# A change to a kernel

A Trainium2 kernel in raw Bass. Each change is traced through the code before it is run; then its result is given, and at the end why.

## The inputs

From the reference program:

~~~python
kernel_name = 'mk_conv_preact_d2_conv_nchw64_2e1203'
~~~

The reference program's inputs, by name, type and shape:

~~~text
x: float32 [8, 64, 256, 256]
L0_conv_weights1: float32 [64, 64, 32, 32]
L0_conv_weights2: float32 [64, 64, 32, 32]
L1_conv_Wq: float32 [64, 64]
L1_conv_bq: float32 [64]
L1_conv_Wk: float32 [64, 64]
L1_conv_bk: float32 [64]
L1_conv_Wv: float32 [64, 64]
L1_conv_bv: float32 [64]
L1_conv_Wo: float32 [8, 64]
L1_conv_bo: float32 [8]
~~~

## The kernel

This version passes the check below. Parts that the changes do not touch are left out, as marked.

~~~python
from contextlib import ExitStack
import concourse.bass as bass
import numpy as np
from concourse import mybir
F32 = mybir.dt.float32
I32 = mybir.dt.int32
U32 = mybir.dt.uint32
ALU = mybir.AluOpType
ACT = mybir.ActivationFunctionType
AX = mybir.AxisListType
P = 128
B, C, H, W = 8, 64, 256, 256
MODES = 32
KH = 2 * MODES
R = 4
GP = 512
J = GP // P
GROUPS = H * W // GP
GROUP_BITS = GROUPS.bit_length() - 1
NG = J * R
SEG = GROUPS // 4
TURN = 8
RX = 8
RR = 4
RP = 4
EPS = 1e-5
CA = C + 1
QO = CA + 2 * R
LAST = TURN - 1
HELPED = NG - 2
EARLY = J - 1
SPREAD = TURN - 1
PIECES = 4
RW = 4
STEPS = 4
VG = 8
C_DR = 0
C_DC = C_DR + 2 * KH
C_DH = C_DC + 2 * MODES
C_DW = C_DH + 2 * P
C_ID = C_DW + W
C_GX = C_ID + P
C_GY = C_GX + NG
C_GM = C_GY + GROUPS + TURN
C_SUM = C_GM + P
C_END = C_SUM + 3 * C - 1
# ... lines 47 to 51 left out
    def weight(k, n):
        return np.where((k == 0) | (k == n - 1), 1.0, 2.0)
    def cosine(a, b, n):
        return np.cos(np.pi * ((a * b) % (2 * (n - 1))) / (n - 1))
# ... lines 56 to 75 left out
def batches(eng, body):
    body(0, 0)
    with eng.Fori(0, (B - 2) // 2) as i:
        body(2 * i + 1, 1)
        body(2 * i + 2, 0)
    body(B - 1, 1)
def slots(eng, body, first=False, last=False, count=SEG):
    turns = count // TURN
    lo, hi = (1 if first else 0), (turns - 1 if last else turns)
    if first:
        for u in range(TURN):
            body(u, u)
    with eng.Fori(lo, hi) as t:
        for u in range(TURN):
            body(TURN * t + u, u)
    if last:
        for u in range(TURN):
            body(TURN * (turns - 1) + u, u)
def uses(s, u, ring):
    return (s - u) // TURN * (TURN // ring) + u // ring + 1
def buffer_of(u):
    return RR if u == LAST else u % RR
def buffer_uses(G, u):
    v = buffer_of(u)
    turns = (G - u) // TURN
    return 2 * turns + u // RR + 1 if v < RR - 1 else turns + 1
def cut(i, piece=0, pieces=1):
    a, b = P * i // SPREAD, P * (i + 1) // SPREAD
    return a + (b - a) * piece // pieces
def units_of(s):
    m, t = divmod(s, SEG // 2)
    first = SEG // 2 * m
    if t < 2:
        return ()
    return (first + 2 * (t - 2), first + 2 * (t - 2) + 1) if t < 4 else (first + t,)
def loads_of(s):
    early = {0: (0, 1), 1: (2, 3), 2: (), 3: (4, 5), 4: (6,), 5: (7,),
             16: (18,), 17: (19,), 18: (), 19: (20, 21), 20: (22,), 21: (23,)}
    return early[s] if s in early else (s + 2,) if s + 2 < SEG else ()
def is_end(s):
    return isinstance(s, int) and s == SEG
def reached(s, lag):
    return not isinstance(s, int) or s >= lag
def value(eng, v):
    return v if isinstance(v, int) else eng.to_reg(v)
def at_least(eng, sem, value):
    if isinstance(value, int) and value <= 0:
        return
    eng.wait_ge(sem, value)
def spectral_conv_and_sampled_attention(nc, x, w1, w2, Wq, bq, Wk, bk, Wv, bv, Wo, bo, consts, out):
    ctx = ExitStack()
    with ctx:
        def sb(name, shape, dt=F32):
            return ctx.enter_context(nc.sbuf_tensor(name, shape, dt))
        def sem(name):
            return ctx.enter_context(nc.semaphore(name))
        def sems(name, n):
            return [sem(f"{name}{i}") for i in range(n)]
        x1 = nc.dram_tensor("x1", (B * GROUPS, C, GP), F32, kind="Internal").ap()
        tab = [nc.dram_tensor(f"x1_rows{i}", (H * W, C), F32, kind="Internal").ap() for i in range(2)]
# ... lines 136 to 151 left out
        wob = sb("wob", [2 * R, C + 1])
        woT = sb("woT", [C + 1, 2 * R])
        waug = sb("waug", [CA, 3 * C + 2 * R])
        norm = sb("norm", [C + 1, C + 1])
        wv = sb("wv", [CA, 2, C])
        qkT = sb("qkT", [C, 2 * CA])
        yT = sb("yT", [CA, GP])
        wqo = sb("wqo", [C + 1, 2, QO])
        xg = sb("xg", [C + 1, RX, GP])
        qs = sb("qs", [P, RR, J * CA])
        idx = sb("idx", [P, RR, NG], U32)
        pos = sb("pos", [P, 2, NG])
        posi = sb("posi", [P, 2, NG], I32)
        posr = sb("posr", [P, 2, NG])
        above = sb("above", [P, 2, NG])
        rows = sb("rows", [P, RR + 1, NG, CA])
        xe = sb("xe", [C + 1, GP])
        pose = sb("pose", [P, 2, 2])
        posei = sb("posei", [P, 2, 2], I32)
# ... lines 171 to 185 left out
        V = xd[0:MODES, :, :, :].rearrange("m a g f -> m (a g f)").rearrange("m (o h k) -> m o h k", o=C, h=2)
# ... lines 187 to 201 left out
        def bank(name):
            return ctx.enter_context(nc.psum_tensor(name, [P, 512], F32))
        ps_qo = [bank("ps_qo0"), bank("ps_qo1")]
        ps_y = bank("ps_y")
        ps_m = bank("ps_m")
        off_early = ps_qo[0][:, J * QO:J * QO + 2 * R]
        idx_early = ps_qo[1][0:2, J * QO:J * QO + P]
        ps_a = bank("ps_a")
        ps_b = [bank(f"ps_b{i}") for i in range(3)]
        PM_SUM, PM_GS, PM_MB, PM_W = 0, 4, 64, 128
        PM_QT = PM_W + 2 * C + 2 * R
        PM_QK = PM_QT + 2 * CA
        q = ps_a[:, 0:J * CA]
        attn = ps_a[:, J * CA:J * CA + NG]
        consts_loaded = sem("consts_loaded")
        weights_loaded = sem("weights_loaded")
        memsets_done = sem("memsets_done")
        w_transposed = sem("w_transposed")
        w_copied = sem("w_copied")
        xg_loaded = sems("xg_loaded", RX)
        qo_ready = sem("qo_ready")
        q_copied = sem("q_copied")
        pos_step = sem("pos_step")
        idx_ready = sem("idx_ready")
        gathered = [sems(f"gathered{u}_", 2) for u in range(RR + 1)]
        xe_loaded = sem("xe_loaded")
        early_step = sem("early_step")
        idxe_ready = sem("idxe_ready")
        idxt_ready = sem("idxt_ready")
        rows_from_sp = sem("rows_from_sp")
        rows_from_act = sem("rows_from_act")
        prod_done = sem("prod_done")
        score_ready = sem("score_ready")
        attn_ready = sem("attn_ready")
        q_staged = sem("q_staged")
        y_turned = sem("y_turned")
        y_kept = sem("y_kept")
        qk_ready = sem("qk_ready")
        qk_done = sem("qk_done")
        pv_done = sem("pv_done")
        y_summed = sem("y_summed")
        y_ready = sem("y_ready")
        out_ready = sem("out_ready")
        out_stored = sems("out_stored", RX)
# ... lines 246 to 277 left out
        STAT_STEPS = 11
        def lead(eng):
            eng.wait_ge(consts_loaded, 16)
        def table_complete(eng, b):
            stored = value(eng, 16 * (SEG // 2) * (b + 1))
            lead(eng)
            for k in range(2):
                eng.wait_ge(rows_stored[k], stored)
        def take_rows(eng, engine, which, landed, G, u, par, piece=0, pieces=1):
            if u == 0:
                return
            if piece == 0:
                ready, used = value(eng, (G - u) // TURN + 1), value(eng, G - u)
                lead(eng)
                eng.wait_ge(idxt_ready, ready)
                at_least(eng, pv_done, used)
            a, b = cut(u - 1, piece, pieces), cut(u - 1, piece + 1, pieces)
            _, picked = nc.values_load_multi_w_load_instructions(
                idxt[which:which + 1, a:b], engines=[engine], min_val=0, max_val=H * W - 1,
                skip_runtime_bounds_check_because="the positions are clamped to the image")
            for k, pixel in enumerate(picked):
                p = a + k
                eng.dma_start(rows[p:p + 1, RR, HELPED + which, 0:C], tab[par][bass.ds(pixel, 1), :]).then_inc(landed, 16)
        def load_weights(eng, n, k, halves):
            m, o = k // (SEG // 2), 4 * (k % (SEG // 2))
            used = value(eng, SEG * n + k - RW + 1)
            lead(eng)
            at_least(eng, mixed, used)
            for half in halves:
                eng.dma_start(wm[C * half:C * (half + 1), k % RW, :, :],
                              w_modes[half][:, o:o + 4, GP * m:GP * (m + 1)]).then_inc(wm_loaded[k % RW], 16)
        block = ctx.enter_context(nc.Block())
        @block.sync
        def _(sp):
# ... lines 312 to 317 left out
            def load_planes(n, s, u, again):
                k = 2 * SEG * n + SEG * again + s
                used, read = value(sp, k - RP + 1), value(sp, SEG * n + (SEG if again else s - RP + 1))
                lead(sp)
                at_least(sp, xa_used, used)
                at_least(sp, rowdct_done, read)
                sp.dma_start(xa[:, u % RP, :, :], x_planes[bass.ds(C * n + 2 * s, 2), :, :].rearrange("i p f -> p i f")
                             ).then_inc(xa_loaded[u % RP], 16)
            def load_mixing(n, s, halves=(0, 1)):
                for k in loads_of(s):
                    load_weights(sp, n, k, halves)
            def load_groups(n, s, u):
                at_least(sp, rows_ready, 2 * (SEG * n + s) - 2)
                sp.dma_start(xd[:, u % 2, 0:2, :],
                             x1[bass.ds(GROUPS * n + 4 * s, 4), :, :].rearrange("(i h) c f -> (h c) i f", h=2)
                             ).then_inc(xd_loaded[u % 2], 16)
            def x1_complete(n):
                for k in range(2):
                    sp.wait_ge(x1_stored[k], 16 * (SEG // 2) * (n + 1))
            def load_x1(G, u):
                at_least(sp, out_stored[u], 16 * (uses(G, u, RX) - 1))
                sp.dma_start(xg[0:C, u, :], x1[bass.ds(G, 1), :, :].rearrange("g c f -> c (g f)")
                             ).then_inc(xg_loaded[u], 16)
            def load_early(G):
                read = value(sp, G - TURN + 1)
                lead(sp)
                at_least(sp, qo_ready, read)
                sp.dma_start(xe[0:C, :], x1[bass.ds(G + LAST, 1), :, :].rearrange("g c f -> c (g f)")
                             ).then_inc(xe_loaded, 16)
            def store_out(G, u):
                ready = value(sp, G + 1)
                lead(sp)
                sp.wait_ge(out_ready, ready)
                b, s = G >> GROUP_BITS, G & (GROUPS - 1)
                if not isinstance(G, int):
                    b = b.with_bounds(max_val=B - 1)
                sp.dma_start(out_v[bass.ds(b, 1), :, bass.ds(s, 1), :].rearrange("b c s f -> c (b s f)"),
                             xg[0:C, u, :]).then_inc(out_stored[u], 16)
            def store_and_load(G, u, load=True):
                if not isinstance(G, int) or G >= 4:
                    store_out(G - 4, (u - 4) % TURN)
                if load:
                    load_x1(G + 2, (u + 2) % TURN)
                    if (u + 2) % TURN == 0:
                        load_early(G + 2)
# ... lines 363 to 370 left out
            slots(sp, lambda s, u: load_groups(0, s, u), first=True)
            def batch(b, par):
                n = b + 1
                G0 = GROUPS * b
                table_complete(sp, b)
                def help_gather(G, u):
                    take_rows(sp, mybir.EngineType.SP, 0, rows_from_sp, G, u, par)
                if isinstance(b, int) and b == B - 1:
                    def slot(s, u):
                        store_and_load(G0 + s, u, load=not (isinstance(s, int) and s >= GROUPS - 2))
                        help_gather(G0 + s, u)
                    slots(sp, slot, last=True, count=GROUPS)
                    return
                def slot_a(s, u):
                    store_and_load(G0 + s, u)
                    load_planes(n, s, u, 0)
                    help_gather(G0 + s, u)
                def slot_b(s, u):
                    store_and_load(G0 + SEG + s, u)
                    load_mixing(n, s)
                    help_gather(G0 + SEG + s, u)
                def slot_c(s, u):
                    store_and_load(G0 + 2 * SEG + s, u)
                    load_planes(n, s, u, 1)
                    help_gather(G0 + 2 * SEG + s, u)
                def slot_d(s, u):
                    store_and_load(G0 + 3 * SEG + s, u)
                    if isinstance(s, int) and s == 0:
                        x1_complete(n)
                    load_groups(n, s, u)
                    help_gather(G0 + 3 * SEG + s, u)
# ... lines 402 to 412 left out
        def _(pool):
            def gather(G, u, par):
                ready, used = value(pool, G + 1), value(pool, G - RR + 1)
                lead(pool)
                pool.wait_ge(idx_ready, ready)
                at_least(pool, pv_done, used)
                v = buffer_of(u)
                for k in range(HELPED if u == LAST else NG):
                    nc.gpsimd.indirect_dma_start(
                        out=rows[:, v, k, 0:C], out_offset=None, in_=tab[par],
                        in_offset=bass.IndirectOffsetOnAxis(ap=idx[:, u % RR, k:k + 1], axis=0),
                    ).then_inc(gathered[v][k * 2 // NG], 16)
            def batch(b, par):
                table_complete(pool, b)
                slots(pool, lambda s, u: gather(GROUPS * b + s, u, par),
                      first=isinstance(b, int) and b == 0, count=GROUPS)
            batches(pool, batch)
        @block.tensor
        def _(pe):
            mm_ = nc.tensor.matmul
            pe.wait_ge(consts_loaded, 16)
            def rowdct(n, s, u):
                k = SEG * n + s
                at_least(pe, t1_written, k - 1)
                at_least(pe, rows_copied, 2 * SEG * n)
                pe.wait_ge(xa_loaded[u % RP], 16 * (2 * SEG // RP * n + uses(s, u, RP)))
                T = ps_b[u % 2][:, 0:4 * KH].rearrange("w (v i k) -> w v i k", v=2, i=2)
                for v in range(2):
                    for i in range(2):
                        for j in range(2):
                            a = j * W + v * P
                            last = mm_(T[:, v, i, :], xa[:, u % RP, i, a:a + P], Dr[:, j, :], start=(j == 0), stop=(j == 1))
                last.then_inc(rowdct_done, 1)
# ... lines 446 to 464 left out
            def mix(n, k):
                scaled = value(pe, SEG * n + k + 1)
                lead(pe)
                pe.wait_ge(wm_scaled, scaled)
                m = k // (SEG // 2)
                for i in range(4):
                    o = 4 * (k % (SEG // 2)) + i
                    last = mm_(ps_b[1 + m][:, :], summing[:, C - 1 - o:3 * C - 1 - o], wm[:, k % RW, i, :],
                               start=(o == 0), stop=(o == C - 1))
                last.then_inc(mixed, 1)
            def modes_to_partitions(n):
# ... lines 476 to 478 left out
                for g in range(VG):
# ... lines 480 to 487 left out
                    last.then_inc(of_transposed, 1)
            def stage_b(n, s):
                if s % (SEG // 2) < 2:
                    coldct(n, 2 * (s // (SEG // 2)) + s % (SEG // 2))
                for k in units_of(s):
                    mix(n, k)
            def columns(n, s, u):
                k = SEG * n + s
                pe.wait_ge(v_staged, k + 1)
                at_least(pe, us_ready, k)
                mm_(ps_b[0][:, 0:W], Vs[:, :, :].rearrange("m i k -> m (i k)"), Dw, start=True, stop=True).then_inc(u_ready, 1)
            def planes(n, s, u):
                k = SEG * n + s
                pe.wait_ge(us_ready, k + 1)
                for i in range(2):
                    at_least(pe, x1_written, 2 * k - 1 + i)
                    h = slice(KH * i, KH * (i + 1))
                    for j in range(2):
                        last = mm_(ps_b[1 + i][:, W * j:W * (j + 1)], Dh[h, j, :], Us[h, u % 2, :], start=True, stop=True)
                    last.then_inc(plane_ready, 1)
            def stage_c(n, s, u):
                if not is_end(s):
                    columns(n, s, u)
                if reached(s, 1):
                    planes(n, s - 1, (u - 1) % TURN)
            def turn_rows(n, s, u):
                loaded = value(pe, 16 * (SEG // 2 * n + uses(s, u, 2)))
                lead(pe)
                pe.wait_ge(xd_loaded[u % 2], loaded)
                for half in range(2):
                    copied = value(pe, 2 * (SEG * n + s) + half - 1)
                    lead(pe)
                    at_least(pe, rows_copied, copied)
                    px = xd[:, u % 2, half, :].rearrange("c (p j) -> c j p", j=J)
                    for j in range(J):
                        last = nc.tensor.transpose(ps_b[half][:, P * j:P * (j + 1)], px[:, j, :], ident)
                    last.then_inc(rows_ready, 1)
            def statistic(f):
                pe.wait_ge(stat_step, STAT_STEPS * f + 5)
                for q in range(2):
                    last = mm_(ps_m[0:C, PM_SUM + q:PM_SUM + q + 1], st[:, C * q:C * (q + 1)], ones[:, 0:1],
                               start=True, stop=True)
                last.then_inc(sums_ready, 1)
                pe.wait_ge(stat_step, STAT_STEPS * f + 6)
                mm_(ps_m[:, PM_GS:PM_GS + 2], gmean, cs[:, :], start=True, stop=True).then_inc(sums_ready, 1)
            def spread_mean(n):
                pe.wait_ge(mean_spread, 2 * n + 1)
                mm_(ps_m[:, PM_MB:PM_MB + C], ones[0:C, :], meanc, start=True, stop=True).then_inc(mean_spread, 1)
            def normalised_weights(n):
                pe.wait_ge(norm_ready, 2 * (n + 1))
                mm_(ps_m[0:CA, PM_W:PM_QT], norm[:, :], waug[:, C:3 * C + 2 * R], start=True, stop=True)
                mm_(ps_m[0:C, PM_QT:PM_QT + CA], waug[:, 2 * C:3 * C], norm[:, :], start=True, stop=True)
                mm_(ps_m[0:C, PM_QT + CA:PM_QK], waug[:, 0:C], norm[:, :], start=True, stop=True).then_inc(wn_ready, 1)
                ready = value(pe, n + 1)
                lead(pe)
                pe.wait_ge(qk_ready, ready)
                mm_(ps_m[0:CA, PM_QK:PM_QK + CA], qkT[:, 0:CA], qkT[:, CA:2 * CA], start=True, stop=True)\
                    .then_inc(qk_done, 1)
            def front(G, u, par):
                at_least(pe, q_copied, G - 1)
                pe.wait_ge(xg_loaded[u], 16 * uses(G, u, RX))
                px = xg[:, u, :].rearrange("c (p j) -> c j p", j=J)
                for j in range(J):
                    last = mm_(ps_qo[u % 2][:, QO * j:QO * (j + 1)], px[:, j, :], wqo[:, par, :], start=True, stop=True)
                if u == 0:
                    loaded = value(pe, 2 * G + 16)
                    lead(pe)
                    pe.wait_ge(xe_loaded, loaded)
                    last = mm_(off_early, xe[:, :].rearrange("c (p j) -> c j p", j=J)[:, EARLY, :], wqo[:, par, CA:QO],
                               start=True, stop=True)
                if u == 1:
                    ready = value(pe, (G - 1) // TURN + 1)
                    lead(pe)
                    pe.wait_ge(idxe_ready, ready)
                    last = nc.tensor.transpose(idx_early, idxe[:, :], ident)
                last.then_inc(qo_ready, 1)
            def turn_sums(G):
                summed, written = value(pe, G + 1), value(pe, G)
                lead(pe)
                pe.wait_ge(y_summed, summed)
                at_least(pe, out_ready, written)
                for j in range(J):
                    last = nc.tensor.transpose(ps_y[0:CA, P * j:P * (j + 1)], ysum[:, j, :], ident)
                last.then_inc(y_turned, 1)
            def project(G, wpar):
                kept = value(pe, G + 1)
                lead(pe)
                pe.wait_ge(y_kept, kept)
                mm_(ps_y[0:C, :], wv[:, wpar, :], yT[:, :], start=True, stop=True).then_inc(y_ready, 1)
            slots(pe, lambda s, u: rowdct(0, s, u), first=True)
            pe.wait_ge(weights_loaded, 16 * 8)
# ... lines 579 to 593 left out
            statistic(1)
            normalised_weights(0)
            pe.wait_ge(wkvqo_ready, 3)
            front(0, 0, 0)
            slots(pe, lambda s, u: turn_rows(0, s, u), first=True)
            def batch(b, par):
                n = b + 1
                G0 = GROUPS * b
                first = isinstance(b, int) and b == 0
                def main(G, u, wpar=par, has_next=True, vpar=par):
                    if has_next:
                        front(G + 1, (u + 1) % TURN, wpar)
                    if not isinstance(G, int) or G >= 3:
                        project(G - 3, vpar)
                    if not isinstance(G, int) or G >= 2:
                        turn_sums(G - 2)
                if isinstance(b, int) and b == B - 1:
                    slots(pe, lambda s, u: main(G0 + s, u, has_next=not (isinstance(s, int) and s == GROUPS - 1),
                                                vpar=1 - par if isinstance(s, int) and s < 3 else par),
                          first=True, last=True, count=GROUPS)
                    return
                def slot_a(s, u):
                    main(G0 + s, u, vpar=1 - par if isinstance(s, int) and s < 3 else par)
                    rowdct(n, s, u)
                def slot_b(s, u):
                    main(G0 + SEG + s, u)
                    stage_b(n, s)
                def slot_c(s, u):
                    main(G0 + 2 * SEG + s, u)
                    stage_c(n, s, u)
                def slot_d(s, u):
                    main(G0 + 3 * SEG + s, u, 1 - par if isinstance(s, int) and s == SEG - 1 else par)
                    turn_rows(n, s, u)
                slots(pe, slot_a, first=True)
                statistic(2 * n)
                spread_mean(n)
                for s in range(SEG):
                    slot_b(s, s % TURN)
                modes_to_partitions(n)
                slots(pe, slot_c, first=True)
                stage_c(n, SEG, 0)
                statistic(2 * n + 1)
                normalised_weights(n)
# ... lines 637 to 647 left out
        def _(dve):
# ... lines 649 to 651 left out
            v_.memset(xe[C:C + 1, :], 1.0).then_inc(memsets_done, 1)
            v_.memset(rows[:, :, :, C:CA], 1.0).then_inc(memsets_done, 1)
            v_.memset(norm[C:C + 1, 0:C], 0.0).then_inc(memsets_done, 1)
            v_.memset(norm[C:C + 1, C:C + 1], 1.0).then_inc(memsets_done, 1)
# ... lines 656 to 661 left out
            def plane_statistics(n, s, phase, planes):
                for i in range(2):
                    last = v_.bn_stats(bn[:, bass.ds(2 * s + i, 1), :].rearrange("p c k -> p (c k)"), planes[:, i, :])
                    last.then_inc(bn_done, 1)
                return last
            def rowdct_statistics(n, s, u):
                dve.wait_ge(xa_loaded[u % RP], 16 * (2 * SEG // RP * n + uses(s, u, RP)))
                plane_statistics(n, s, 0, xa[:, u % RP, :, :])
                dve.wait_ge(bn_done, 4 * SEG * n + 2 * s + 2)
                dve.sem_inc(xa_used, 1)
            def scale_spectrum(n, t):
                dve.wait_ge(coldct_done, STEPS * n + t + 1)
                half = ps_b[0][:, GP // 2 * (t % 2):GP // 2 * (t % 2 + 1)]
                v_.tensor_scalar(half, half, rstd[:, 0:1], None, op0=ALU.mult).then_inc(xds_ready, 1)
            def scale_weights(n, k):
                dve.wait_ge(xds_ready, STEPS * n + 2 * (k // (SEG // 2)) + 2)
                dve.wait_ge(wm_loaded[k % RW], 32 * (SEG // RW * n + k // RW + 1))
                v_.tensor_tensor(wm[:, k % RW, :, :], wm[:, k % RW, :, :], ps_b[0][:, :].unsqueeze(1).broadcast_to([P, 4, GP]),
                                 op=ALU.mult).then_inc(wm_scaled, 1)
            def stage_b(n, s):
                if s % (SEG // 2) < 2:
                    scale_spectrum(n, 2 * (s // (SEG // 2)) + s % (SEG // 2))
                for k in units_of(s):
                    scale_weights(n, k)
            def add_planes(n, s, u):
                k = SEG * n + s
                dve.wait_ge(xa_loaded[u % RP], 16 * (2 * SEG // RP * n + SEG // RP + uses(s, u, RP)))
                at_least(dve, x1_stored[u % 2], 16 * (SEG // 2 * n + uses(s, u, 2) - 1))
                for i in range(2):
                    dve.wait_ge(plane_ready, 2 * k + 1 + i)
                    v_.tensor_tensor(x1o[:, u % 2, i, :], ps_b[1 + i][:, :], xa[:, u % RP, i, :], op=ALU.add)\
                        .then_inc(x1_written, 1)
                dve.wait_ge(x1_written, 2 * k + 2)
                dve.sem_inc(xa_used, 1)
                plane_statistics(n, s, 1, x1o[:, u % 2, :, :])
            def stage_c(n, s, u):
                if reached(s, 1):
                    add_planes(n, s - 1, (u - 1) % TURN)
            def keep_rows(n, s, u):
                at_least(dve, rows_stored[u % 2], 16 * (SEG // 2 * n + uses(s, u, 2) - 1))
                for half in range(2):
                    dve.wait_ge(rows_ready, 2 * (SEG * n + s) + half + 1)
                    v_.tensor_copy(xrows[:, u % 2, 2 * half:2 * half + 2, :].rearrange("p h (j c) -> p h j c", j=J),
                                   ps_b[half][:, :].rearrange("p (j h c) -> p h j c", j=J, h=2))\
                        .then_inc(rows_copied, 1)
            def statistic(n, phase):
                f = STAT_STEPS * (2 * n + phase)
                dve.wait_ge(bn_done, 2 * SEG * (2 * n + phase + 1))
                v_.tensor_tensor(msq[:, :, :], bnv[:, :, :, 1], bnv[:, :, :, 1], op=ALU.mult).then_inc(stat_step, 1)
                v_.tensor_tensor(st[:, 0:C], bnv[:, :, 0, 1], bnv[:, :, 1, 1], op=ALU.add).then_inc(stat_step, 1)
                v_.tensor_tensor(st[:, C:2 * C], bnv[:, :, 0, 2], bnv[:, :, 1, 2], op=ALU.add).then_inc(stat_step, 1)
                dve.wait_ge(stat_step, f + 3)
                v_.tensor_tensor(msqs[:, :], msq[:, :, 0], msq[:, :, 1], op=ALU.add).then_inc(stat_step, 1)
                dve.wait_ge(stat_step, f + 4)
                v_.scalar_tensor_tensor(out=st[:, C:2 * C], in0=msqs[:, :], scalar=float(GP // 2), in1=st[:, C:2 * C],
                                        op0=ALU.mult, op1=ALU.add).then_inc(stat_step, 1)
                dve.wait_ge(sums_ready, 2 * (2 * n + phase) + 1)
                v_.tensor_scalar(cs[:, 0:1], ps_m[0:C, PM_SUM:PM_SUM + 1], float(GP // 2), None, op0=ALU.mult)\
                    .then_inc(mean_raw, 1)
                v_.tensor_copy(cs[:, 1:2], ps_m[0:C, PM_SUM + 1:PM_SUM + 2]).then_inc(mean_raw, 1)
                dve.wait_ge(mean_raw, 2 * (2 * n + phase) + 2)
                dve.sem_inc(stat_step, 1)
                dve.wait_ge(sums_ready, 2 * (2 * n + phase) + 2)
                v_.tensor_copy(gs[:, :], ps_m[:, PM_GS:PM_GS + 2]).then_inc(stat_step, 1)
                dve.wait_ge(stat_step, f + 7)
                v_.tensor_tensor(mm[:, :], gs[:, 0:1], gs[:, 0:1], op=ALU.mult).then_inc(stat_step, 1)
                dve.wait_ge(stat_step, f + 8)
                v_.tensor_tensor(var[:, :], gs[:, 1:2], mm[:, :], op=ALU.subtract).then_inc(stat_step, 1)
                dve.wait_ge(stat_step, f + 9)
                v_.tensor_scalar(vare[:, :], var[:, :], 0.0, EPS, op0=ALU.max, op1=ALU.add).then_inc(stat_step, 1)
                dve.wait_ge(std_ready, 2 * n + phase + 1)
                v_.reciprocal(rstd[:, :], std[:, :]).then_inc(stat_step, 1)
                dve.wait_ge(stat_step, f + 11)
            def subtract_mean(n):
                v_.tensor_scalar(meanc, gmean[:, 0:C], cs[:, 0:1], None, op0=ALU.mult).then_inc(mean_spread, 1)
                dve.wait_ge(mean_spread, 2 * n + 2)
                dve.wait_ge(t1_written, SEG * (n + 1))
                for v in range(2):
                    v_.scalar_tensor_tensor(out=T1[:, v, 0, :], in0=ps_m[:, PM_MB:PM_MB + C], scalar=-2.0 * (H - 1),
                                            in1=T1[:, v, 0, :], op0=ALU.mult, op1=ALU.add).then_inc(t1_adjusted, 1)
            def normalisation(n):
                v_.tensor_scalar(norm[0:C, 0:C], ident[0:C, 0:C], rstd[0:C, 0:1], None, op0=ALU.mult)\
                    .then_inc(norm_ready, 1)
                v_.scalar_tensor_tensor(out=norm[0:C, C:C + 1], in0=gs[0:C, 0:1], scalar=-1.0, in1=rstd[0:C, :],
                                        op0=ALU.mult, op1=ALU.mult).then_inc(norm_ready, 1)
            def front(G, s, u):
                off = ps_qo[u % 2][:, 0:QO * J].rearrange("p (j q) -> p j q", j=J)[:, :, CA:QO]\
                    .rearrange("p j (r a) -> p j r a", a=2)
                px = pos[:, 0, :].rearrange("p (j r) -> p j r", j=J)
                py = pos[:, 1, :].rearrange("p (j r) -> p j r", j=J)
                dve.wait_ge(qo_ready, G + 1)
                v_.tensor_tensor(px, off[:, :, :, 0], gridx.rearrange("p (j r) -> p j r", j=J), op=ALU.add)\
                    .then_inc(pos_step, 1)
                v_.tensor_scalar(py, off[:, :, :, 1], gridy[:, bass.ds(s, 1)], None, op0=ALU.add).then_inc(pos_step, 1)
                dve.wait_ge(pos_step, 7 * G + 2)
                v_.tensor_scalar(pos[:, :, :], pos[:, :, :], 0.0, float(W - 1), op0=ALU.max, op1=ALU.min)\
                    .then_inc(pos_step, 1)
                dve.wait_ge(pos_step, 7 * G + 3)
                v_.tensor_copy(posi[:, :, :], pos[:, :, :]).then_inc(pos_step, 1)
                dve.wait_ge(pos_step, 7 * G + 4)
                v_.tensor_copy(posr[:, :, :], posi[:, :, :]).then_inc(pos_step, 1)
                dve.wait_ge(pos_step, 7 * G + 5)
                v_.tensor_tensor(above[:, :, :], posr[:, :, :], pos[:, :, :], op=ALU.is_gt).then_inc(pos_step, 1)
                dve.wait_ge(pos_step, 7 * G + 6)
                v_.tensor_tensor(posr[:, :, :], posr[:, :, :], above[:, :, :], op=ALU.subtract).then_inc(pos_step, 1)
                dve.wait_ge(pos_step, 7 * G + 7)
                v_.scalar_tensor_tensor(out=idx[:, u % RR, :], in0=posr[:, 1, :], scalar=float(W), in1=posr[:, 0, :],
                                        op0=ALU.mult, op1=ALU.add).then_inc(idx_ready, 1)
                if u == 0:
                    early_front(G, s)
            def early_front(G, s):
                off = off_early.rearrange("p (r a) -> p r a", a=2)[:, R - 2:R, :]
                done = 7 * (G // TURN)
                v_.tensor_tensor(pose[:, 0, :], off[:, :, 0], gridx[:, HELPED:NG], op=ALU.add).then_inc(early_step, 1)
                v_.tensor_scalar(pose[:, 1, :], off[:, :, 1], gridy[:, bass.ds(s + LAST, 1)], None, op0=ALU.add)\
                    .then_inc(early_step, 1)
                dve.wait_ge(early_step, done + 2)
                v_.tensor_scalar(pose[:, :, :], pose[:, :, :], 0.0, float(W - 1), op0=ALU.max, op1=ALU.min)\
                    .then_inc(early_step, 1)
                dve.wait_ge(early_step, done + 3)
                v_.tensor_copy(posei[:, :, :], pose[:, :, :]).then_inc(early_step, 1)
                dve.wait_ge(early_step, done + 4)
                v_.tensor_copy(poser[:, :, :], posei[:, :, :]).then_inc(early_step, 1)
                dve.wait_ge(early_step, done + 5)
                v_.tensor_tensor(abovee[:, :, :], poser[:, :, :], pose[:, :, :], op=ALU.is_gt).then_inc(early_step, 1)
                dve.wait_ge(early_step, done + 6)
                v_.tensor_tensor(poser[:, :, :], poser[:, :, :], abovee[:, :, :], op=ALU.subtract).then_inc(early_step, 1)
                dve.wait_ge(early_step, done + 7)
                v_.scalar_tensor_tensor(out=idxe[:, :], in0=poser[:, 1, :], scalar=float(W), in1=poser[:, 0, :],
                                        op0=ALU.mult, op1=ALU.add).then_inc(idxe_ready, 1)
            def attend(G, u):
                v = buffer_of(u)
                for k in range(2):
                    columns = (HELPED if u == LAST else NG) - NG // 2 if k else NG // 2
                    dve.wait_ge(gathered[v][k], 16 * columns * buffer_uses(G, u))
                if u == LAST:
                    dve.wait_ge(rows_from_sp, 16 * P * ((G - LAST) // TURN + 1))
                    dve.wait_ge(rows_from_act, 16 * P * ((G - LAST) // TURN + 1))
                dve.wait_ge(q_staged, G + 1)
                at_least(dve, y_summed, G)
                q_px = q.rearrange("p (j c) -> p j c", j=J).unsqueeze(2).broadcast_to([P, J, R, CA])
                v_.tensor_tensor(prod[:, :, :].rearrange("p (j r) c -> p j r c", j=J),
                                 rows[:, v, :, :].rearrange("p (j r) c -> p j r c", j=J), q_px, op=ALU.mult)\
                    .then_inc(prod_done, 1)
                dve.wait_ge(prod_done, G + 1)
                v_.tensor_reduce(score[:, :], prod[:, :, :], axis=AX.X, op=ALU.add).then_inc(score_ready, 1)
                dve.wait_ge(attn_ready, G + 1)
                v_.tensor_tensor(pv[:, :, :], rows[:, v, :, :],
                                 attn.unsqueeze(2).broadcast_to([P, NG, CA]), op=ALU.mult).then_inc(pv_done, 1)
                at_least(dve, y_turned, G)
                dve.wait_ge(pv_done, G + 1)
                v_.tensor_reduce(ysum[:, :, :], pv[:, :, :].rearrange("p (j r) c -> p j c r", j=J), axis=AX.X, op=ALU.add)\
                    .then_inc(y_summed, 1)
            def finish(G, u):
                dve.wait_ge(y_ready, G + 1)
                x1_px = xg[0:C, u, :].rearrange("c (p j) -> c j p", j=J)
                v_.tensor_tensor(x1_px, ps_y[0:C, :].rearrange("c (j p) -> c j p", j=J), x1_px, op=ALU.add)\
                    .then_inc(out_ready, 1)
# ... lines 820 to 827 left out
            normalisation(0)
            front(0, 0, 0)
            slots(dve, lambda s, u: keep_rows(0, s, u), first=True)
            def batch(b, par):
                n = b + 1
                G0 = GROUPS * b
                first = isinstance(b, int) and b == 0
                def main(s, u, prepare=None, has_next=True):
                    G = G0 + s
                    if has_next:
                        front(G + 1, s + 1, (u + 1) % TURN)
                    if not isinstance(G, int) or G >= 3:
                        finish(G - 3, (u - 3) % TURN)
                    if prepare:
                        prepare()
                    if not isinstance(G, int) or G >= 1:
                        attend(G - 1, (u - 1) % TURN)
                if isinstance(b, int) and b == B - 1:
                    slots(dve, lambda s, u: main(s, u, None, not (isinstance(s, int) and s == GROUPS - 1)),
                          last=True, count=GROUPS)
                    return
                def slot_a(s, u):
                    main(s, u, lambda: rowdct_statistics(n, s, u))
                def slot_b(s, u):
                    main(SEG + s, u, lambda: stage_b(n, s))
                def slot_c(s, u):
                    main(2 * SEG + s, u, lambda: stage_c(n, s, u))
# ... lines 855 to 870 left out
        def _(act):
            def copy(o, i):
                return nc.scalar.activation(o, i, ACT.Copy)
            def keep_rowdct(n, s, u, rows_piece=None):
                if rows_piece:
                    for i in range(PIECES - 1):
                        rows_piece(i)
                act.wait_ge(rowdct_done, SEG * n + s + 1)
                for i in range(2):
                    last = copy(T1[:, :, :, bass.ds(2 * s + i, 1)].rearrange("w v k c -> w v (k c)"),
                                ps_b[u % 2][:, 0:4 * KH].rearrange("w (v i k) -> w v i k", v=2, i=2)[:, :, i, :])
                last.then_inc(t1_written, 1)
            def modes_to_partitions(n):
                act.wait_ge(mixed, SEG * (n + 1))
                at_least(act, of_transposed, VG * n)
                for m in range(2):
                    copy(ofs[:, GP * m:GP * (m + 1)], ps_b[1 + m][:, :]).then_inc(ofs_ready, 1)
                for g in range(VG):
                    act.wait_ge(of_transposed, VG * n + g + 1)
                    a, b = MODES // VG * g, MODES // VG * (g + 1)
                    copy(V[:, :, :, a:b].rearrange("m o h k -> m k h o"),
                         ps_b[g % 3][0:MODES, :].rearrange("m (k h o) -> m k h o", k=MODES // VG, h=2)).then_inc(v_written, 1)
            def stage_channels(n, s, u):
                k = SEG * n + s
                act.wait_ge(memsets_done, 10)
                at_least(act, u_ready, k)
                for i in range(2):
                    last = copy(Vs[MODES * i:MODES * (i + 1), i, :],
                                V[:, bass.ds(2 * s + i, 1), :, :].rearrange("m o h k -> m (o h k)"))
                last.then_inc(v_staged, 1)
            def keep_columns(n, s, u):
                k = SEG * n + s
                act.wait_ge(u_ready, k + 1)
                at_least(act, plane_ready, 2 * (k - 1))
                copy(Us[:, u % 2, :], ps_b[0][:, 0:W]).then_inc(us_ready, 1)
            def store_x1(n, s, u):
                k = SEG * n + s
                act.wait_ge(x1_written, 2 * k + 2)
                act.dma_start(x1[bass.ds(GROUPS * n, GROUPS), bass.ds(2 * s, 2), :], x1o[:, u % 2, :, :])\
                    .then_inc(x1_stored[u % 2], 16)
            def stage_c(n, s, u, rows_piece=None):
                if not is_end(s):
                    stage_channels(n, s, u)
                if rows_piece:
                    rows_piece(0)
                if reached(s, 2):
                    store_x1(n, s - 2, (u - 2) % TURN)
                if rows_piece:
                    rows_piece(1)
                    rows_piece(2)
                if not is_end(s):
                    keep_columns(n, s, u)
                else:
                    store_x1(n, SEG - 1, TURN - 1)
            def before_c(n):
                act.wait_ge(v_written, VG * (n + 1))
                for k in range(2):
                    at_least(act, rows_stored[k], 16 * (SEG // 2) * n)
            def keep_rows(n, s, u, par, rows_piece=None):
                if rows_piece:
                    for i in range(PIECES - 1):
                        rows_piece(i)
                act.wait_ge(rows_copied, 2 * (SEG * n + s) + 2)
                act.dma_start(tab_v[par][bass.ds(4 * s, 4), :, :].rearrange("g p f -> p g f"), xrows[:, u % 2, :, :])\
                    .then_inc(rows_stored[u % 2], 16)
            def deviation(n, phase):
                act.wait_ge(stat_step, STAT_STEPS * (2 * n + phase) + 10)
                nc.scalar.activation(std[:, :], vare[:, :], ACT.Sqrt).then_inc(std_ready, 1)
            def keep_weights(n, par):
                act.wait_ge(wn_ready, n + 1)
                copy(wv[:, par, :], ps_m[0:CA, PM_W:PM_W + C]).then_inc(wkvqo_ready, 1)
                copy(wqo[:, par, CA:QO], ps_m[0:CA, PM_W + 2 * C:PM_QT]).then_inc(wkvqo_ready, 1)
                copy(qkT[:, :], ps_m[0:C, PM_QT:PM_QK]).then_inc(qk_ready, 1)
                act.wait_ge(qk_done, n + 1)
                copy(wqo[:, par, 0:CA], ps_m[0:CA, PM_QK:PM_QK + CA]).then_inc(wkvqo_ready, 1)
            def front(G, u):
                act.wait_ge(qo_ready, G + 1)
                act.wait_ge(pos_step, 7 * G + 2)
                if u == 0:
                    act.wait_ge(early_step, 7 * (G // TURN) + 2)
                if u == 1:
                    at_least(act, rows_from_sp, 16 * P * ((G - 1) // TURN))
                    at_least(act, rows_from_act, 16 * P * ((G - 1) // TURN))
                    copy(idxt[:, :], idx_early).then_inc(idxt_ready, 1)
                at_least(act, q_staged, G - RR + 1)
                copy(qs[:, u % RR, :].rearrange("p (j c) -> p j c", j=J),
                     ps_qo[u % 2][:, 0:QO * J].rearrange("p (j q) -> p j q", j=J)[:, :, 0:CA]).then_inc(q_copied, 1)
            def keep_sums(G):
                act.wait_ge(y_turned, G + 1)
                at_least(act, y_ready, G)
                copy(yT[:, :], ps_y[0:CA, :]).then_inc(y_kept, 1)
            def attend(G, u, rows_piece=None):
                act.wait_ge(q_copied, G + 1)
                at_least(act, pv_done, G)
                copy(q, qs[:, u % RR, :]).then_inc(q_staged, 1)
                if rows_piece:
                    rows_piece(PIECES - 1)
                act.wait_ge(score_ready, G + 1)
                nc.scalar.activation(attn, score[:, :], ACT.Sigmoid, scale=float(C) ** -0.5)\
                    .then_inc(attn_ready, 1)
            for k in range(RW):
                load_weights(act, 0, k, (1,))
            slots(act, lambda s, u: keep_rowdct(0, s, u), first=True)
            act.wait_ge(w_transposed, 1)
            copy(waug[:, 0:3 * C], ps_m[0:C + 1, 0:3 * C]).then_inc(w_copied, 1)
            copy(woT[:, :], ps_m[0:C + 1, 3 * C:3 * C + 2 * R]).then_inc(w_copied, 1)
            act.wait_ge(w_transposed, 2)
            copy(waug[:, 3 * C:3 * C + 2 * R], ps_m[0:C + 1, 256:256 + 2 * R]).then_inc(w_copied, 1)
            deviation(0, 0)
            for k in range(RW, SEG):
# ... lines 981 to 987 left out
            front(0, 0)
            slots(act, lambda s, u: keep_rows(0, s, u, 0), first=True)
            def batch(b, par):
                n = b + 1
                G0 = GROUPS * b
                first = isinstance(b, int) and b == 0
                def main(G, u, prepare=None, has_next=True):
                    def rows_piece(i):
                        take_rows(act, mybir.EngineType.Activation, 1, rows_from_act, G, u, par, i, PIECES)
                    if has_next:
                        front(G + 1, (u + 1) % TURN)
                    if prepare:
                        prepare(rows_piece)
                    else:
                        for i in range(PIECES - 1):
                            rows_piece(i)
                    if not isinstance(G, int) or G >= 2:
                        keep_sums(G - 2)
                    if not isinstance(G, int) or G >= 1:
                        attend(G - 1, (u - 1) % TURN, rows_piece)
                table_complete(act, b)
                if isinstance(b, int) and b == B - 1:
                    slots(act, lambda s, u: main(G0 + s, u, None, not (isinstance(s, int) and s == GROUPS - 1)),
                          last=True, count=GROUPS)
                    return
                def slot_a(s, u):
                    main(G0 + s, u, lambda rows_piece: keep_rowdct(n, s, u, rows_piece))
                def slot_b(s, u):
                    main(G0 + SEG + s, u)
                def slot_c(s, u):
                    main(G0 + 2 * SEG + s, u, lambda rows_piece: stage_c(n, s, u, rows_piece))
                def slot_d(s, u):
                    main(G0 + 3 * SEG + s, u, lambda rows_piece: keep_rows(n, s, u, 1 - par, rows_piece))
# ... lines 1021 to 1034 left out
_INS = ["x", "L0_conv_weights1", "L0_conv_weights2", "L1_conv_Wq", "L1_conv_bq", "L1_conv_Wk", "L1_conv_bk",
        "L1_conv_Wv", "L1_conv_bv", "L1_conv_Wo", "L1_conv_bo"]
def kernel(**inputs):
# ... lines 1038 to 1044 left out
    for name, a in named:
        arrays[f"in_{name}"] = a
        args.append(nc.dram_tensor(f"in_{name}", a.shape, _mybir.dt.from_np(a.dtype), kind="ExternalInput").ap())
    args.append(nc.dram_tensor("out_x", (B, C, H, W), _mybir.dt.float32, kind="ExternalOutput").ap())
# ... lines 1049 to 1052 left out
~~~

## The check

Each version is built for the chip and then run in the instruction-level simulator with its race detector on. The run must end, and the outputs must be finite and agree with the reference within bounds. A version can fail by a data race, a semaphore race, a deadlock, NaN or inf, wrong values, a read of memory that it has not written, or a refusal by the build. The simulator fills memory that was never written with NaN and refuses most reads of bytes that still belong to an earlier tile. The race detector takes semaphore waits and drains, with what follows from them, as order. Queue order serves between TensorE's matmuls and transposes, except in the row-tile case below; on another engine it does not order a compute instruction's write after an earlier compute instruction's read, whatever the distance. It also counts as data races, when nothing orders them, two engines on one PSUM bank and 32-partition quadrant, reads included; two matmuls from different row tiles of one tiling mode into one bank and quadrant; and two Pool instructions in which different Q7 cores both read or both write the same 16 partitions, the cores being counted from each operand's start partition. A wait on an engine's compute instruction covers its earlier compute instructions. Most reads of SBUF or PSUM bytes last written under another tensor's name are refused, padding included.

## Change 1, to the kernel above

~~~diff
--- before.py
+++ after.py
@@ -158,7 +158,6 @@
         yT = sb("yT", [CA, GP])
         wqo = sb("wqo", [C + 1, 2, QO])
         xg = sb("xg", [C + 1, RX, GP])
-        qs = sb("qs", [P, RR, J * CA])
         idx = sb("idx", [P, RR, NG], U32)
         pos = sb("pos", [P, 2, NG])
         posi = sb("posi", [P, 2, NG], I32)
@@ -211,8 +210,7 @@
         PM_SUM, PM_GS, PM_MB, PM_W = 0, 4, 64, 128
         PM_QT = PM_W + 2 * C + 2 * R
         PM_QK = PM_QT + 2 * CA
-        q = ps_a[:, 0:J * CA]
-        attn = ps_a[:, J * CA:J * CA + NG]
+        attn = ps_a[:, 0:NG]
         consts_loaded = sem("consts_loaded")
         weights_loaded = sem("weights_loaded")
         memsets_done = sem("memsets_done")
@@ -220,7 +218,6 @@
         w_copied = sem("w_copied")
         xg_loaded = sems("xg_loaded", RX)
         qo_ready = sem("qo_ready")
-        q_copied = sem("q_copied")
         pos_step = sem("pos_step")
         idx_ready = sem("idx_ready")
         gathered = [sems(f"gathered{u}_", 2) for u in range(RR + 1)]
@@ -233,7 +230,6 @@
         prod_done = sem("prod_done")
         score_ready = sem("score_ready")
         attn_ready = sem("attn_ready")
-        q_staged = sem("q_staged")
         y_turned = sem("y_turned")
         y_kept = sem("y_kept")
         qk_ready = sem("qk_ready")
@@ -544,7 +540,13 @@
                 mm_(ps_m[0:CA, PM_QK:PM_QK + CA], qkT[:, 0:CA], qkT[:, CA:2 * CA], start=True, stop=True)\
                     .then_inc(qk_done, 1)
             def front(G, u, par):
-                at_least(pe, q_copied, G - 1)
+                multiplied = value(pe, G - 1)
+                lead(pe)
+                at_least(pe, prod_done, multiplied)
+                if u == 3:
+                    taken = value(pe, (G - 3) // TURN + 1)
+                    lead(pe)
+                    pe.wait_ge(idxt_ready, taken)
                 pe.wait_ge(xg_loaded[u], 16 * uses(G, u, RX))
                 px = xg[:, u, :].rearrange("c (p j) -> c j p", j=J)
                 for j in range(J):
@@ -600,30 +602,29 @@
                 n = b + 1
                 G0 = GROUPS * b
                 first = isinstance(b, int) and b == 0
-                def main(G, u, wpar=par, has_next=True, vpar=par):
-                    if has_next:
-                        front(G + 1, (u + 1) % TURN, wpar)
+                def main(G, u, prepare=None, wpar=par, has_next=True, vpar=par):
                     if not isinstance(G, int) or G >= 3:
                         project(G - 3, vpar)
                     if not isinstance(G, int) or G >= 2:
                         turn_sums(G - 2)
+                    if prepare:
+                        prepare()
+                    if has_next:
+                        front(G + 1, (u + 1) % TURN, wpar)
                 if isinstance(b, int) and b == B - 1:
                     slots(pe, lambda s, u: main(G0 + s, u, has_next=not (isinstance(s, int) and s == GROUPS - 1),
                                                 vpar=1 - par if isinstance(s, int) and s < 3 else par),
                           first=True, last=True, count=GROUPS)
                     return
                 def slot_a(s, u):
-                    main(G0 + s, u, vpar=1 - par if isinstance(s, int) and s < 3 else par)
-                    rowdct(n, s, u)
+                    main(G0 + s, u, lambda: rowdct(n, s, u), vpar=1 - par if isinstance(s, int) and s < 3 else par)
                 def slot_b(s, u):
-                    main(G0 + SEG + s, u)
-                    stage_b(n, s)
+                    main(G0 + SEG + s, u, lambda: stage_b(n, s))
                 def slot_c(s, u):
-                    main(G0 + 2 * SEG + s, u)
-                    stage_c(n, s, u)
+                    main(G0 + 2 * SEG + s, u, lambda: stage_c(n, s, u))
                 def slot_d(s, u):
-                    main(G0 + 3 * SEG + s, u, 1 - par if isinstance(s, int) and s == SEG - 1 else par)
-                    turn_rows(n, s, u)
+                    main(G0 + 3 * SEG + s, u, lambda: turn_rows(n, s, u),
+                         1 - par if isinstance(s, int) and s == SEG - 1 else par)
                 slots(pe, slot_a, first=True)
                 statistic(2 * n)
                 spread_mean(n)
@@ -797,9 +798,8 @@
                 if u == LAST:
                     dve.wait_ge(rows_from_sp, 16 * P * ((G - LAST) // TURN + 1))
                     dve.wait_ge(rows_from_act, 16 * P * ((G - LAST) // TURN + 1))
-                dve.wait_ge(q_staged, G + 1)
                 at_least(dve, y_summed, G)
-                q_px = q.rearrange("p (j c) -> p j c", j=J).unsqueeze(2).broadcast_to([P, J, R, CA])
+                q_px = ps_qo[u % 2][:, 0:QO * J].rearrange("p (j q) -> p j q", j=J)[:, :, 0:CA].unsqueeze(2).broadcast_to([P, J, R, CA])
                 v_.tensor_tensor(prod[:, :, :].rearrange("p (j r) c -> p j r c", j=J),
                                  rows[:, v, :, :].rearrange("p (j r) c -> p j r c", j=J), q_px, op=ALU.mult)\
                     .then_inc(prod_done, 1)
@@ -834,14 +834,14 @@
                 first = isinstance(b, int) and b == 0
                 def main(s, u, prepare=None, has_next=True):
                     G = G0 + s
-                    if has_next:
-                        front(G + 1, s + 1, (u + 1) % TURN)
                     if not isinstance(G, int) or G >= 3:
                         finish(G - 3, (u - 3) % TURN)
                     if prepare:
                         prepare()
                     if not isinstance(G, int) or G >= 1:
                         attend(G - 1, (u - 1) % TURN)
+                    if has_next:
+                        front(G + 1, s + 1, (u + 1) % TURN)
                 if isinstance(b, int) and b == B - 1:
                     slots(dve, lambda s, u: main(s, u, None, not (isinstance(s, int) and s == GROUPS - 1)),
                           last=True, count=GROUPS)
@@ -944,25 +944,17 @@
                 act.wait_ge(qk_done, n + 1)
                 copy(wqo[:, par, 0:CA], ps_m[0:CA, PM_QK:PM_QK + CA]).then_inc(wkvqo_ready, 1)
             def front(G, u):
-                act.wait_ge(qo_ready, G + 1)
-                act.wait_ge(pos_step, 7 * G + 2)
-                if u == 0:
-                    act.wait_ge(early_step, 7 * (G // TURN) + 2)
                 if u == 1:
+                    act.wait_ge(qo_ready, G + 1)
+                    act.wait_ge(pos_step, 7 * G + 2)
                     at_least(act, rows_from_sp, 16 * P * ((G - 1) // TURN))
                     at_least(act, rows_from_act, 16 * P * ((G - 1) // TURN))
                     copy(idxt[:, :], idx_early).then_inc(idxt_ready, 1)
-                at_least(act, q_staged, G - RR + 1)
-                copy(qs[:, u % RR, :].rearrange("p (j c) -> p j c", j=J),
-                     ps_qo[u % 2][:, 0:QO * J].rearrange("p (j q) -> p j q", j=J)[:, :, 0:CA]).then_inc(q_copied, 1)
             def keep_sums(G):
                 act.wait_ge(y_turned, G + 1)
                 at_least(act, y_ready, G)
                 copy(yT[:, :], ps_y[0:CA, :]).then_inc(y_kept, 1)
             def attend(G, u, rows_piece=None):
-                act.wait_ge(q_copied, G + 1)
-                at_least(act, pv_done, G)
-                copy(q, qs[:, u % RR, :]).then_inc(q_staged, 1)
                 if rows_piece:
                     rows_piece(PIECES - 1)
                 act.wait_ge(score_ready, G + 1)
~~~

### Trace

1. The hunks in order.
 - `qs` (SBUF) goes. `q` goes, and `attn` moves to `ps_a[:, 0:NG]`.
 - Semaphores `q_copied` and `q_staged` go.
 - PE `front`: the wait becomes `prod_done >= G - 1`, and at u == 3 `idxt_ready >= (G - 3) // TURN + 1` is added. Banks `ps_qo[0/1]`.
 - PE `main`: order becomes project, turn_sums, prepare, front, and the stage work becomes `prepare`.
 - DVE `attend`: q is read straight from `ps_qo[u % 2]`, with the `q_staged` wait gone.
 - DVE `main`: `front(G + 1)` moves from first to last, behind `attend(G - 1)`.
 - ACT `front`: only the u == 1 copy to `idxt` remains, with its `qo_ready` and `pos_step` waits inside that branch.
 - ACT `attend`: the q copy and its waits on `q_copied` and `pv_done` go.

2. Shapes and legality of the new operand. CA = 65, QO = 73, J = 4, so q lies in columns 0..291 with step 73 per j. `off_early` takes 292..299 and `idx_early` takes 292..419, all inside 512. The view stays P, J, R, CA with a zero step on r, as `q_px` had before, only the j step differing. The multiply has `rows` in SBUF and one PSUM tensor, which the Trainium skill's PSUM page allows for VectorE (at most one tensor input from PSUM). Closed.

3. Does PE overwrite q in a bank still being read? Front(G) writes the bank of G - 2. `prod_done` reaches G - 1 when the product of group G - 2 is complete. Sample: front(2) needs 1, the product of group 0; front(9) needs 8, the product of group 7. The offset reads of group G - 2, early ones included, precede that product on DVE, and a wait on an instruction covers its earlier ones. Closed by `at_least(pe, prod_done, multiplied)`.

4. Does PE collide with ACT's `copy(idxt, idx_early)` in `ps_qo[1]`? The transpose is in front(1), front(9), and so on. The next writer of bank 1 is front(3), front(11). With G = 3 the wait is `idxt_ready >= 1`; with G = 11 it is 2. Closed by the added u == 3 wait.

5. Does DVE's product of group 1 collide with ACT's `idxt` copy in `ps_qo[1]`, quadrant 0? The removed `q_staged` wait used to be one link. DVE attend(1) follows attend(0), which held `dve.wait_ge(attn_ready, G + 1)`, value 1. ACT raises that in attend(0) of its slot 1, while the copy is in front(1) of its slot 0. The wait on the sigmoid covers the copy. The same chain holds for group 9 through `attn_ready >= 9`. In the other direction, the copy waits for `pos_step >= 7 * G + 2`, which follows DVE's earlier product in that bank and this group's offset reads. Race closed, but that `pos_step` wait now depends on where DVE's front stands.

6. Is `attn` still protected without the `pv_done` wait? ACT's sigmoid for G waits for `score_ready >= G + 1`. DVE issues the score reduction of G after the pv multiply of G - 1 and the sum that waits for it. The old reader is finished. Closed. `prod` is protected by `at_least(dve, y_summed, G)`, since that sum comes after the score reduction.

7. Can the new orders make progress? Slot 0 first.
 - PE main(0): no project, no turn_sums; rowdct, then front(1) with `prod_done >= 0` (no wait) and `idxe_ready >= 1`, given by DVE front(0) before the batch. It raises `qo_ready` to 2.
 - DVE main(0): statistics, no attend, then front(1): `pos_step` goes to 9 and on to 14.
 - ACT main(0): front(1, 1) waits for `qo_ready >= 2` and `pos_step >= 9`; both arrive.
 No cycle here, because attend(-1) does not exist.

8. Slot 1, the middle of a turn.
 - PE: front(2) waits for `prod_done >= 1`.
 - DVE: attend(0) multiplies (`prod_done` = 1), scores, waits for `attn_ready >= 1`.
 - ACT: front(2, 2) is now empty; then the prepare part, then attend(0) raises `attn_ready` to 1.
 - DVE completes attend(0), then front(2).
 Slots 2 to 7 have (u + 1) % TURN equal to 3, 4, 5, 6, 7 and 0, so ACT's front stays empty. PE turn_sums(G - 2) needs DVE's earlier sum and finish(G - 3), which follows project(G - 3) of the same PE slot. No cycle from those.

9. Slot 8, u == 0. After slot 7 ACT has run attend(0) to attend(6), so `attn_ready` is 7.
 - ACT main(8): its printed body is unchanged and begins `if has_next: front(G + 1, (u + 1) % TURN)`, so front(9, 1). It waits for `qo_ready >= 10` and `pos_step >= 7 * 9 + 2 = 65`.
 - PE front(9) needs `prod_done >= 8`, the product of group 7, and `idxe_ready >= 2` from DVE front(8) in slot 7. Both are obtainable, so `qo_ready` can reach 10.
 - `pos_step`: DVE front(0) to front(8) give 7 * 9 = 63. The next two come only from DVE front(9), now last in DVE slot 8.
 - Ahead of it stands attend(7), which stops at `dve.wait_ge(attn_ready, G + 1)`, value 8.
 - `attn_ready` = 8 comes from ACT attend(7), in ACT's slot 8 behind front(9, 1).
 ACT waits for 65 with 63 present, and DVE waits for 8 with 7 present. Each release is behind the other's wait.

10. Can anything else raise either count? `pos_step` is incremented only in DVE `front`, and `attn_ready` only by ACT's sigmoid. The early path raises `early_step`, not `pos_step`. Neither engine's queue lets a later instruction pass a wait. Formerly DVE front(9) stood before attend(7), so 65 was reachable. The left-out batch parts cannot change this order inside `main`, which is printed. The cycle is certain.

11. Remaining place: could a race or bad read appear before slot 8? `idx[:, u % RR]` is rewritten by front(G) after attend(G - 4) waited for its gathers. `xe` reload still waits for `qo_ready`. `idxt` is rewritten only after `rows_from_sp` and `rows_from_act`. Nothing found.

12. Weighing: the bank sharing, which is the visible risk, is ordered by `prod_done`, `idxt_ready` and `attn_ready`. The moved DVE front closes a cycle with ACT's u == 1 wait at the first turn boundary past zero, on every schedule. The forecast is a hang in batch 0, slot 8.

Verdict before the run: it deadlocks (chance of passing: 3 in 100).

### Result

The version deadlocked.

~~~text
DeadlockException: Deadlock detected!
simulate(): machine quiescent with 10 timeline(s) still parked — deadlock:
  Core 0: ACT waits for DVE, DVE waits for ACT.
  The program has branches, so an instruction said to be still to come may never run.
  Core 0: ACT is stuck at I-92083 (FusedRegOps, just before kernel.py:873): pos_step (Sem114) is 63 and must be >= 65. DVE I-47062 (TensorTensor, kernel.py:754) would add 1, but comes 4 instructions after I-47055, where DVE is stuck; 1448 more instructions would add to it.
  Core 0: DVE is stuck at I-47055 (TensorTensor, kernel.py:809): attn_ready (Sem134) is 7 and must be >= 8. ACT I-63097 (Activation, kernel.py:961) would add 1, but comes 11 instructions after I-92083, where ACT is stuck; 160 more instructions would add to it.
  Core 0: PE is stuck at I-36016 (Matmult, kernel.py:578): y_kept (Sem136) is 6 and must be >= 7. ACT I-63095 (Activation, kernel.py:873) would add 1, but comes 10 instructions after I-92083, where ACT is stuck; 161 more instructions would add to it.
  Core 0: PL is stuck at I-32853 (EventSemaphore, just before kernel.py:417): idx_ready (Sem115) is 9 and must be >= 10. DVE I-47097 (TensorScalarPtr, kernel.py:769) would add 1, but comes 18 instructions after I-47055, where DVE is stuck; 206 more instructions would add to it.
  Core 0: SP is stuck at I-1654 (EventSemaphore, just before kernel.py:291): idxt_ready (Sem129) is 1 and must be >= 2. ACT I-63071 (
~~~

## Trying a fix

Step 9 found this: ACT at `pos_step` 63 of 65 is `front(9, 1)`; DVE at `attn_ready` 7 of 8 is `attend(7)`. PE, Pool and the cut SP line follow. ACT must run `attend(G - 1)` before that copy, matching the moved DVE and PE fronts.

~~~diff
--- before.py
+++ after.py
@@ -987,6 +987,4 @@
                     def rows_piece(i):
                         take_rows(act, mybir.EngineType.Activation, 1, rows_from_act, G, u, par, i, PIECES)
-                    if has_next:
-                        front(G + 1, (u + 1) % TURN)
                     if prepare:
                         prepare(rows_piece)
@@ -998,4 +996,6 @@
                     if not isinstance(G, int) or G >= 1:
                         attend(G - 1, (u - 1) % TURN, rows_piece)
+                    if has_next:
+                        front(G + 1, (u + 1) % TURN)
                 table_complete(act, b)
                 if isinstance(b, int) and b == B - 1:
~~~

ACT now raises `attn_ready` to 8 before waiting for `pos_step >= 65`, so DVE reaches `front(9)`. The copy still precedes slot 9, whose `take_rows` needs `idxt_ready >= 2`. DVE's product of group 9 follows `attn_ready >= 9`, which ACT raises after the copy, so bank `ps_qo[1]` stays ordered. The remaining risk is a later fault in left-out boundary or tail lines that the hang concealed; the printed orders show none. Chance of passing: 86 in 100.

The patched version passed the check.

The run confirms that moving ACT's `front` behind `attend` lets every slot and boundary finish with no race reported; the patched version was not run on a chip. It cures the fault and adds no wait. It keeps the whole change. ACT gives up trying the `idxt` copy ahead of its other slot work, though the moved DVE front had already pushed that copy's `pos_step` release behind `attend`. No other printed place needs mending.

## Why change 1 failed

The deciding rule is from the code: each wait's only remaining release is behind the other wait. Before the change both DVE and ACT `main` ran `front(G + 1)` ahead of `attend(G - 1)`, so the position steps were posted before DVE waited for the sigmoid. The Trainium skill's PSUM page calls the ScalarE and VectorE queues strict FIFO, so a chip would hang as well (not run).

The trace in hindsight. The forecast made before the run was right. Steps 9 and 10 decided it and hold: the first found the cycle, the second ruled out other sources. Step 10 mentioned left-out batch parts but rested on the printed `main`. The failing run also shows how far PE came: it waits in `project(6)` of slot 9, so `front(9)` was already issued, as step 9 allowed. SP's wait for `idxt_ready` 2 is the missing copy. The orderings closed in steps 3 to 6 were not tested past that hang by the failing run; the patched version keeps those waits and completes the check.

To carry over. When a call is moved behind another in one engine's loop, check every wait on its semaphores in the other engines' loops, and run by hand the first rare-branch trip (here u == 1 at group 9) that also has an earlier group's work pending (here `attend(7)`), since the first such trip at group 1 has none.
